# A change to a kernel

A Trainium2 kernel in raw Bass. Each change is traced through the code before it is run; then its result is given, and at the end why.

## The inputs

The reference program's inputs, by name, type and shape:

~~~text
x: float32 [6250, 256]
src: int32 [100000]
dst: int32 [100000]
edge_attr_64: float32 [100000, 64]
edge_weight: float32 [100000]
L0_gnn_ln_g: float32 [256]
L0_gnn_ln_b: float32 [256]
L0_gnn_Wq: float32 [256, 256]
L0_gnn_bq: float32 [256]
L0_gnn_Wk: float32 [256, 256]
L0_gnn_bk: float32 [256]
L0_gnn_Wv: float32 [256, 256]
L0_gnn_bv: float32 [256]
L0_gnn_Wo: float32 [256, 256]
L0_gnn_bo: float32 [256]
L0_gnn_Wdk: float32 [256, 64]
L0_gnn_bdk: float32 [256]
L0_gnn_Wdv: float32 [256, 64]
L0_gnn_bdv: float32 [256]
L0_ffn_Wr: float32 [256, 8]
L0_ffn_br: float32 [8]
L0_ffn_ln_g: float32 [8, 256]
L0_ffn_ln_b: float32 [8, 256]
L0_ffn_W1: float32 [8, 256, 1024]
L0_ffn_b1: float32 [8, 1024]
L0_ffn_W2: float32 [8, 1024, 256]
L0_ffn_b2: float32 [8, 256]
~~~

## The kernel

This version passes the check below. Parts that the changes do not touch are left out, as marked.

~~~python
import math
from contextlib import ExitStack
import concourse.bass as bass
from concourse import mybir
P = 128
N = 6250
E = 100000
D = 256
R = 64
NE = 8
HID = 1024
DC = D // P
KC = HID // P
NT = -(-N // P)
# ... lines 15 to 28 left out
MAX_IT = MAX_ITEMS // ITEMS_IT
FULL = ET // P
REST = ET - FULL * P
# ... lines 32 to 37 stand in the diff
BF16 = mybir.dt.bfloat16
F32R = mybir.dt.float32r
ALU = mybir.AluOpType
ACT = mybir.ActivationFunctionType
AX = mybir.AxisListType.X
def ds(start, size):
    return bass.ds(start, size)
def over_tiles(eng, count, body):
    for t in range(2):
        body(t, t, 0, False)
    with eng.Fori(1, count // 2) as i:
# ... lines 49 to 52 left out
def over_sevens(eng, body):
    for u in range(7):
        body(u, u, 0)
    with eng.Fori(1, NT // 7) as i:
        for u in range(7):
            body(7 * i + u, u, i)
def slot_free(eng, sem, n, per=1):
    if not (isinstance(n, int) and n == 0):
        eng.wait_ge(sem, n * per)
class Chain:
    def __init__(self, eng, sem):
        self.eng, self.sem, self.n = eng, sem, 0
    def __call__(self, ins):
        self.n += 1
        ins.then_inc(self.sem, 1)
        self.eng.wait_ge(self.sem, self.n)
def build_program(nc, a, out):
    ctx = ExitStack()
    with ctx:
        def dram(name, shape, dt=F32):
            return nc.dram_tensor(name, shape, dt, kind="Internal").ap()
        kv_table = dram("kv_table", [NT * P, 2 * D])
        res_table = dram("res_table", [NT * P, D])
        range_rows = dram("range_rows", [2, (FULL + 1) * P])
# ... lines 77 to 84 stand in the diff
            return in_use[-1]
        def next_phase():
            nc.clear_and_free_semaphores(in_use)
            in_use.clear()
            nc.all_engine_barrier()
        def outer(name, shape, dt=F32):
            return ctx.enter_context(nc.sbuf_tensor(name, shape, dt))
        ident = outer("ident", [P, P])
        iota_free = outer("iota_free", [P, P])
        iota_part = outer("iota_part", [P, 1])
        ones = outer("ones", [P, P])
        n_run = outer("n_run", [P, 2], I32)
        stats = outer("stats", [P, NT, 6])
        ln_s = outer("ln_s", [P, 8, NT])
        slot_i = outer("slot_i", [P, NT, 2], I32)
        w_top = outer("w_top", [P, NT, 2])
        expert_i = outer("expert_i", [1, SGS + 1], I32)
        bounds = outer("bounds", [1, NE + 2], I32)
        agg_room, q_room = ExitStack(), ExitStack()
        agg = agg_room.enter_context(nc.sbuf_tensor("agg", [P, NT * D], F32))[:, :]
        q_hi = q_room.enter_context(nc.sbuf_tensor("q_hi", [P, NT * D], F32R, side="right"))[:, :]
        q_lo = q_room.enter_context(nc.sbuf_tensor("q_lo", [P, NT * D], F32R, side="right"))[:, :]
        mean, var, rstd, rstd2, bias_r, bias_s, tmp_a, tmp_b = (ln_s[:, k, :] for k in range(8))
        def norm_scales(dve, act_sem, chain, sqrt_sem, step):
# ... lines 109 to 117 left out
            chain(dve.tensor_tensor(tmp_a, ev, od, ALU.subtract))
# ... lines 119 to 129 left out
            refine(rstd2, tmp_a)
            chain(dve.tensor_tensor(rstd2, rstd2, rstd, ALU.mult))
            chain(dve.scalar_tensor_tensor(out=bias_r, in0=mean, scalar=-1.0, in1=rstd, op0=ALU.mult, op1=ALU.mult))
            chain(dve.scalar_tensor_tensor(out=bias_s, in0=mean, scalar=-1.0, in1=rstd2, op0=ALU.mult, op1=ALU.mult))
# ... lines 134 to 137 left out
        with ExitStack() as s1:
            def sb(name, shape, dt=F32):
                return s1.enter_context(nc.sbuf_tensor(name, shape, dt))
            def ps(name, shape):
                return s1.enter_context(nc.psum_tensor(name, shape, F32))
# ... lines 143 to 185 left out
            block = s1.enter_context(nc.Block())
            G = NT // 7
            x_rows = a["x"].rearrange("(t p) d -> p t d", p=P)
            @block.sync
            def _(sp):
                for k in range(7):
                    sp.dma_start(xt[:, k * G:(k + 1) * G, :], x_rows[:, k * G:(k + 1) * G, :]).then_inc(s_x[k], 16)
                sp.dma_start(wqkv[:, :, :], a["wqkv_t"].rearrange("(c p) n -> p c n", p=P)).then_inc(s_w, 16)
                sp.dma_start(g_col[:, :], a["gnn_g"]).then_inc(s_w, 16)
                sp.dma_start(b_col[:, :], a["gnn_b"]).then_inc(s_w, 16)
                sp.dma_start(bias_in[:, :], a["bqkv"]).then_inc(s_bin, 16)
                def store(t, s, n, last):
                    sp.wait_ge(evacuated[s], 2 * (n + 1))
                    sp.dma_start(kv_table[ds(t * P, P), :], kv_out[:, s, :]).then_inc(kv_stored[s], 16)
                over_tiles(sp, NT, store)
                sp.wait_ge(kv_stored[0], 16 * (NT // 2 + 1))
                sp.wait_ge(kv_stored[1], 16 * (NT // 2))
            @block.gpsimd
            def _(pool):
                c = Chain(pool, s_const)
                c(pool.memset(ones[:, :], 1.0))
                c(pool.affine_select(out=ident[:, :], in_=ones[:, :], compare_op=ALU.is_equal, fill=0.0, base=0,
                                     pattern=[[-1, P]], channel_multiplier=1))
                c(pool.iota(iota_free[:, :], pattern=[[1, P]], base=0, channel_multiplier=0,
                            allow_small_or_imprecise_dtypes=True))
                c(pool.iota(iota_part[:, :], pattern=[[0, 1]], base=0, channel_multiplier=1,
                            allow_small_or_imprecise_dtypes=True))
# ... lines 213 to 223 left out
            def _(act):
                norm_roots(act, s_root, s_var)
                act.wait_ge(s_scales, 1)
                def normalise(t, s, n, last):
# ... lines 228 to 231 left out
                    act.activation(agg[:, ds(t * D, D)], agg[:, ds(t * D, D)], ACT.Identity,
                                   scale=tmp_a[:, ds(t, 1)], bias=bias_r[:, ds(t, 1)]).then_inc(res_made, 1)
                def round_turned(s, n):
# ... lines 235 to 238 left out
                    act.activation(turned_hi[:, s, :], tp[:, s, 0:D], ACT.Copy).then_inc(rounded[s], 1)
# ... lines 240 to 254 left out
            def _(dve):
# ... lines 256 to 279 left out
                def copy(s, n):
                    slot_free(dve, projected[s], n)
                    dve.wait_ge(rounded[s], n + 1)
                    dve.tensor_tensor(turned_lo[:, s, :], tp[:, s, 0:D], turned_hi[:, s, :].bitcast(F32),
                                      ALU.subtract).then_inc(copied[s], 1)
# ... lines 285 to 297 left out
            def _(pe):
# ... lines 299 to 329 left out
        with ExitStack() as s2:
            def sb(name, shape, dt=F32):
                return s2.enter_context(nc.sbuf_tensor(name, shape, dt))
# ... lines 333 to 391 left out
            def _(sp):
# ... lines 393 to 418 left out
            def _(pool):
                c = Chain(pool, s_pc2)
                pool.iota(iota_row[:, :], pattern=[[1, MAX_IT]], base=0, channel_multiplier=0,
                          allow_small_or_imprecise_dtypes=True).then_inc(s_iota, 1)
                pool.iota(j_col[:, :], pattern=[[0, 1]], base=-CH, channel_multiplier=1,
                          allow_small_or_imprecise_dtypes=True).then_inc(s_iota, 1)
                c(pool.memset(agg, 0.0))
                pool.wait_ge(s_count, 1)
                chunks = pool.value_load(n_run[0:1, 1:2], min_val=1, max_val=MAX_CH)
                with pool.Fori(0, chunks) as k:
                    pool.wait_ge(tiles_known, k + 1)
                    pool.sem_inc(gate_p, 1)
                    for row, name in ((src_g, "src"), (dst_g, "dst"), (ew_g, "edge_weight")):
                        pool.indirect_dma_start(row[0:CH, :], None, a[name],
                                                bass.IndirectOffsetOnAxis(ap=tab_i[0:CH, 0:1], axis=0)) \
                            .then_inc(gathered, 16)
            @block.vector
            def _(dve):
# ... lines 437 to 482 left out
                LINKS = 18
                with dve.Fori(0, chunks) as k:
                    done = 0
                    def link(ins):
                        nonlocal done
                        done += 1
                        ins.then_inc(s_link, 1)
                        dve.wait_ge(s_link, k * LINKS + done)
# ... lines 491 to 527 left out
                    for m in range(3):
                        ins = dve.tensor_copy(meta_out[:, :, m, :],
                                              meta_ps[:, m, 0:CH].rearrange("p (h u) -> p h u", u=U))
                    ins.then_inc(meta_copied, 1)
            @block.scalar
            def _(act):
                act.wait_ge(s_count, 1)
                chunks = act.value_load(n_run[0:1, 1:2], min_val=1, max_val=MAX_CH)
                with act.Fori(0, chunks) as k:
                    act.wait_ge(turn_ready, k + 1)
                    act.sem_inc(gate_a, 1)
                    act.activation(ew_turn[0:CH, :], ew_turn[0:CH, :], ACT.Sin, scale=-2.0 * math.pi,
                                   bias=half_pi[0:CH, 0:1]).then_inc(sin_made, 1)
            @block.tensor
            def _(pe):
                pe.wait_ge(s_spread, 1)
                pe.matmul(meta_ps[:, 0, 0:3 * P], ones[:, :], spread[:, :, :].rearrange("p m b -> p (m b)"),
                          start=True, stop=True).then_inc(s_by_block, 1)
                pe.wait_ge(s_count, 1)
                chunks = pe.value_load(n_run[0:1, 1:2], min_val=1, max_val=MAX_CH)
                with pe.Fori(0, chunks) as k:
                    pe.wait_ge(metas_made, 3 * k + 3)
                    for m in range(3):
                        mm = pe.transpose(meta_ps[:, m, 0:CH], metas[0:CH, m, :], ident[0:CH, 0:CH])
                    mm.then_inc(metas_turned, 1)
        next_phase()
        with ExitStack() as s3:
            def sb(name, shape, dt=F32):
                return s3.enter_context(nc.sbuf_tensor(name, shape, dt))
            def ps(name, shape):
                return s3.enter_context(nc.psum_tensor(name, shape, F32))
# ... lines 559 to 627 left out
            def done(eng, sems, at):
# ... lines 629 to 644 left out
            def _(sp):
# ... lines 646 to 648 left out
                def half_step(h, half):
# ... lines 650 to 658 left out
                    for p in range(PAIRS):
                        if p % 2 == 0:
                            group_done(sp, turned, half - 1, p // 2)
                            sp.dma_start(rel_in[:, p // 2, :],
                                         rel_rows[ds(half * U + 2 * p, 4), :].rearrange("u e -> (u e)")
                                         .unsqueeze(0).to_broadcast([P, 4 * P])).then_inc(rel_landed[p // 2], 16)
# ... lines 665 to 677 left out
            def _(pool):
                pool.wait_ge(s_w_parts, 4)
                pool.sem_inc(gate_pool, 1)
                pool.tensor_scalar(neg_part[:, :], iota_part[:, :], -1.0, None, ALU.mult).then_inc(s_npart, 1)
# ... lines 682 to 704 left out
            def _(act):
                act.wait_ge(s_wd, 48)
                act.activation(w_hi[:, :], w_in, ACT.Copy).then_inc(s_w_hi, 1)
                act.activation(b_hi.bitcast(F32R), b_in, ACT.Copy).then_inc(s_w_hi, 1)
# ... lines 709 to 717 left out
                def one_hots_t(half, g):
# ... lines 719 to 727 left out
                    act.activation(onehot_t[:, g, :], distance, ACT.Relu, bias=1.0,
                                   scale=-1.0).then_inc(onehot_t_made[g], 1)
# ... lines 730 to 756 left out
            def _(pe):
# ... lines 758 to 803 left out
            def _(dve):
                dve.wait_ge(s_w_hi, 2)
                dve.tensor_copy(ones_r[:, :], ones[0:2, :]).then_inc(s_w_parts, 1)
                dve.tensor_tensor(w_lo[:, :], w_in, w_hi[:, :].bitcast(F32), ALU.subtract).then_inc(s_w_parts, 1)
# ... lines 808 to 825 left out
                def one_hots(at):
                    h, half, p = at
                    if exists(half):
                        done(dve, factor_made, at)
                        done(dve, sum_made, before(h, half, p, 3))
                        for k in range(2):
                            ins = dve.tensor_scalar(onehot[:, p % 3, k, :], iota_free[:, :],
                                                    meta_in[:, h, 0, 2 * p + k:2 * p + k + 1],
                                                    factor[:, p % 3, k:k + 1], ALU.is_equal, ALU.mult)
                        ins.then_inc(onehot_made[p % 3], 1)
                def logits(h, half, p):
                    done(dve, q_made, (h, half, p))
                    done(dve, kv_made, (h, half, p))
                    for k in range(2):
                        kd = kv_in[:, 2 * p + k, 0:D]
                        ins = dve.tensor_tensor_reduce(kd, kd, q_ps[:, k, :], 1.0, 0.0, ALU.mult, ALU.add,
                                                       logit[:, p % 3, k:k + 1])
                    ins.then_inc(logit_made[p % 3], 1)
                def add(at):
                    h, half, p = at
                    if exists(half):
# ... lines 847 to 851 left out
                        done(dve, added, before(h, half, p, 1))
# ... lines 853 to 867 left out
        q_room.close()
        qx = ctx.enter_context(nc.sbuf_tensor("qx", [P, NT * D], F32, side="right"))[:, :]
        next_phase()
        with ExitStack() as s4:
            def sb(name, shape, dt=F32):
                return s4.enter_context(nc.sbuf_tensor(name, shape, dt))
            def ps(name, shape):
                return s4.enter_context(nc.psum_tensor(name, shape, F32))
# ... lines 876 to 896 left out
            block = s4.enter_context(nc.Block())
            G = NT // 7
            @block.sync
            def _(sp):
                sp.dma_start(wo[:, :, :], a["wo_t"].rearrange("(c p) n -> p c n", p=P)).then_inc(wo_landed, 16)
                sp.dma_start(bo[:, :], a["bo"].to_broadcast([P, D])).then_inc(bo_landed, 16)
                for k in range(7):
                    sp.dma_start(qx[:, k * G * D:(k + 1) * G * D].rearrange("p (t d) -> p t d", d=D),
                                 res_table[k * G * P:(k + 1) * G * P, :].rearrange("(t p) d -> p t d", p=P)) \
                        .then_inc(res_landed[k], 16)
            @block.gpsimd
            def _(pool):
                pool.wait_ge(bo_landed, 16)
                for k in range(7):
                    pool.wait_ge(res_landed[k], 16)
                    pool.sem_inc(gate4p, 1)
                    with pool.Fori(k * G, (k + 1) * G) as t:
                        pool.tensor_tensor(qx[:, ds(t * D, D)], qx[:, ds(t * D, D)], bo[:, :], ALU.add) \
                            .then_inc(res_biased, 1)
            @block.scalar
            def _(act):
                def stage(t, s, n, last):
                    slot_free(act, turned4[s], n)
                    act.sem_inc(gate4, 1)
                    act.activation(agg_in[:, s, :], agg[:, ds(t * D, D)], ACT.Copy).then_inc(staged[s], 1)
                over_tiles(act, NT, stage)
                norm_roots(act, s_root4, s_var4)
            @block.tensor
            def _(pe):
                pe.wait_ge(wo_landed, 16)
                def transposes(s, n):
                    slot_free(pe, copied4[s], n)
# ... lines 929 to 932 left out
                def product(t, s, n, last):
                    if not last:
                        transposes(1 - s, n + s)
                    slot_free(pe, x2_made[s], n)
# ... lines 937 to 944 left out
            def _(dve):
                c = Chain(dve, s_c4)
                def copy(s, n):
                    slot_free(dve, prod_made[s], n)
                    dve.wait_ge(turned4[s], n + 1)
                    dve.tensor_copy(agg_t[:, s, :], tp[:, s, 0:D]).then_inc(copied4[s], 1)
                def add(t, s, n, last):
# ... lines 952 to 955 left out
                    dve.tensor_tensor(qx[:, ds(t * D, D)], qx[:, ds(t * D, D)], prod[:, s, 0:D], ALU.add) \
                        .then_inc(x2_made[s], 1)
                    dve.wait_ge(x2_made[s], n + 1)
                    dve.bn_stats(stats[:, ds(t, 1), :].rearrange("p a b -> p (a b)"), qx[:, ds(t * D, D)]) \
                        .then_inc(stats_made, 1)
                copy(0, 0)
                over_tiles(dve, NT, add)
                dve.wait_ge(stats_made, NT)
# ... lines 964 to 975 stand in the diff
            z_t = sb("z_t", [P, 2, D])
            tri = sb("tri", [P, P])
# ... lines 978 to 983 stand in the diff
            work = sb("work", [P, NT, NE])
            cum = sb("cum", [P, NE, NT])
            cmp = sb("cmp", [P, NE, NT])
            over = sb("over", [1, SGS + 1, NE - 1])
# ... lines 988 to 992 left out
            base = sb("base", [P, NE])
            slot_f = sb("slot_f", [P, NT, 2])
            expert_f = sb("expert_f", [1, SGS + 1])
# ... lines 996 to 1001 left out
            filled = named("filled")
# ... lines 1003 to 1012 left out
            const5 = named("const5")
            s_c5 = named("s_c5")
            block = s5.enter_context(nc.Block())
            @block.sync
            def _(sp):
                sp.dma_start(wr[:, :, :], a["wr"].rearrange("(c p) e -> p c e", p=P)).then_inc(wr_landed, 16)
                sp.dma_start(br[:, :], a["br"].to_broadcast([P, NE])).then_inc(wr_landed, 16)
                sp.wait_ge(zero_made, 1)
# ... lines 1021 to 1031 stand in the diff
                c = Chain(pool, const5)
                c(pool.affine_select(out=tri[:, :], in_=ones[:, :], compare_op=ALU.is_gt, fill=0.0, base=0,
                                     pattern=[[1, P]], channel_multiplier=-1))
                c(pool.iota(down[:, :], pattern=[[-1, NE]], base=NE, channel_multiplier=0,
                            allow_small_or_imprecise_dtypes=True))
# ... lines 1037 to 1042 stand in the diff
                def norm(t, s, n, last):
                    slot_free(act, turned5[s], n)
                    act.sem_inc(gate5, 1)
                    act.activation(z[:, s, :], qx[:, ds(t * D, D)], ACT.Identity, scale=rstd[:, ds(t, 1)],
                                   bias=bias_r[:, ds(t, 1)]).then_inc(z_made[s], 1)
                over_tiles(act, NT, norm)
                act.wait_ge(gap_made, 1)
                act.activation(m2[:, :], m2[:, :], ACT.Exp).then_inc(exp_made, 1)
            @block.tensor
            def _(pe):
                pe.wait_ge(wr_landed, 32)
                def transposes(s, n):
                    slot_free(pe, copied5[s], n)
                    pe.wait_ge(z_made[s], n + 1)
                    for k in range(DC):
                        mm = pe.transpose(tp[:, s, k * P:(k + 1) * P], z[:, s, k * P:(k + 1) * P], ident[:, :])
                    mm.then_inc(turned5[s], 1)
                def logits(t, s, n, last):
                    if not last:
                        transposes(1 - s, n + s)
                    pe.wait_ge(copied5[s], n + 1)
                    o = lg_ps[:, ds(t * NE, NE)]
                    for k in range(DC):
                        mm = pe.matmul(o, z_t[:, s, k * P:(k + 1) * P], wr[:, k, :], start=(k == 0),
                                       stop=(k == DC - 1))
                    mm.then_inc(lg_made[s], 1)
# ... lines 1069 to 1075 stand in the diff
            @block.vector
            def _(dve):
                c = Chain(dve, s_c5)
                def copy(t, s, n, last):
                    slot_free(dve, lg_made[s], n)
                    dve.wait_ge(turned5[s], n + 1)
                    dve.tensor_copy(z_t[:, s, :], tp[:, s, 0:D]).then_inc(copied5[s], 1)
# ... lines 1083 to 1089 stand in the diff
                down_b = down[:, :].unsqueeze(1).to_broadcast([P, NT, NE])
                def wide(v):
                    return v[:, :].unsqueeze(2).to_broadcast([P, NT, NE])
                def best(m, hot):
                    c(dve.tensor_reduce(m[:, :], lg[:, :, :], AX, ALU.max))
                    c(dve.tensor_tensor(work[:, :, :], lg[:, :, :], wide(m), ALU.is_ge))
# ... lines 1096 to 1098 left out
                best(m1, hot1)
                c(dve.scalar_tensor_tensor(out=lg[:, :, :], in0=hot1[:, :, :], scalar=-3.0e38, in1=lg[:, :, :],
                                           op0=ALU.mult, op1=ALU.add))
                best(m2, hot2)
                c(dve.tensor_tensor(work[:, :, :], hot1[:, :, :], hot2[:, :, :], ALU.add))
                dve.sem_inc(hot_made, 1)
                c(dve.tensor_tensor(m2[:, :], m2[:, :], m1[:, :], ALU.subtract))
                dve.sem_inc(gap_made, 1)
                dve.wait_ge(exp_made, 1)
# ... lines 1108 to 1113 stand in the diff
                    c(dve.tensor_tensor_scan(cum[:, e, :], ones[:, 0:NT], tot[:, :, e], 0.0, ALU.mult, ALU.add))
                c(dve.tensor_tensor(cmp[:, :, :], cum[:, :, NT - 1:NT].to_broadcast([P, NE, NT]),
                                    rows[:, :].unsqueeze(1).to_broadcast([P, NE, NT]), ALU.is_gt))
# ... lines 1117 to 1119 left out
                c(dve.tensor_tensor(base[:, :], end[:, :], n_groups[:, :], ALU.subtract))
                c(dve.tensor_scalar(base[:, :], base[:, :], float(G256), None, ALU.mult))
                c(dve.tensor_tensor(work[:, :, :], cum[:, :, :].rearrange("p e t -> p t e"), tot, ALU.subtract))
                c(dve.tensor_tensor(work[:, :, :], work[:, :, :],
                                    rank[:, 0:NT * NE].rearrange("p (t e) -> p t e", e=NE), ALU.add))
                c(dve.tensor_tensor(work[:, :, :], work[:, :, :],
                                    base[:, :].unsqueeze(1).to_broadcast([P, NT, NE]), ALU.add))
                for k, hot in enumerate((hot1, hot2)):
                    c(dve.tensor_tensor(hot[:, :, :], hot[:, :, :], work[:, :, :], ALU.mult))
                    c(dve.tensor_reduce(slot_f[:, :, k], hot[:, :, :], AX, ALU.add))
                c(dve.tensor_copy(slot_i[:, :, :], slot_f[:, :, :]))
                c(dve.tensor_tensor(over[:, :, :], numbers[0:1, :].unsqueeze(2).to_broadcast([1, SGS + 1, NE - 1]),
                                    end[0:1, 0:NE - 1].unsqueeze(1).to_broadcast([1, SGS + 1, NE - 1]), ALU.is_ge))
# ... lines 1133 to 1136 left out
                c(dve.tensor_copy(bounds[:, :], bounds_f[:, :]))
        next_phase()
        raw_room = ctx.enter_context(ExitStack())
        def late(name, shape, dt=F32):
            return raw_room.enter_context(nc.sbuf_tensor(name, shape, dt))
# ... lines 1142 to 1148 left out
        def load_weights(eng, e, landed):
            for m, name in enumerate(("w1", "w2")):
                eng.dma_start(raw[m][:, :].rearrange("p (c n) -> p c n", c=(DC, KC)[m]),
                              a[name][ds(e, 1)].rearrange("a (c p) n -> p (a c) n", p=P)).then_inc(landed, 16)
        def flat_parts(s):
# ... lines 1154 to 1169 stand in the diff
                    sp.dma_start(tile, a[name]).then_inc(small_landed, 16)
                sp.dma_start(b2_rows[:, :], a["b2"].to_broadcast([P, NE * D])).then_inc(small_landed, 16)
                for e in range(2):
# ... lines 1173 to 1179 stand in the diff
                for e in range(2):
                    dve.wait_ge(first_landed, 32 * e + 32)
                    for m, (hi, lo) in enumerate(flat_parts(e)):
                        c(dve.tensor_copy(hi, raw[m][:, :]))
                        c(dve.tensor_tensor(lo, raw[m][:, :], hi.bitcast(F32), ALU.subtract))
            @block.scalar
            def _(act):
# ... lines 1187 to 1201 stand in the diff
                                                xn[:, s, :], None).then_inc(scattered[s], 16)
                over_sevens(pool, scatter)
                for s in range(7):
                    pool.wait_ge(scattered[s], 32 * (NT // 7))
        next_phase()
        with ExitStack() as s7:
            def sb(name, shape, dt=F32):
# ... lines 1209 to 1215 stand in the diff
            h = sb("h", [P, KC, G256])
            h_hi = sb("h_hi", [P, KC, G256], F32R)
            h_lo = sb("h_lo", [P, KC, G256], F32R)
            y = sb("y", [P, 2, D])
            warm = sb("warm", [P, 1])
            xt_ps = ps("xt_ps", [P, DC, G256])
            h_ps = ps("h_ps", [P, KC, G256])
            y_ps = ps("y_ps", [P, 2, 512])
            BANKS = KC // 2
            raw_landed = named("raw_landed")
            weights_split = named("weights_split")
# ... lines 1227 to 1232 left out
            gelu_made = named("gelu_made")
            h_rounded = named("h_rounded")
# ... lines 1235 to 1241 stand in the diff
            def groups(eng):
                return eng.value_load(bounds[0:1, NE + 1:NE + 2], min_val=1, max_val=SGS)
            def expert(eng, g):
                return eng.value_load(expert_i[0:1, ds(g, 1)], min_val=0, max_val=NE - 1)
# ... lines 1246 to 1291 stand in the diff
                def turn(g):
                    pe.wait_ge(xs_landed, 16 * g + 16)
                    for k in range(2):
                        for c in range(DC):
                            mm = pe.transpose(xt_ps[:, c, k * P:(k + 1) * P], xs[:, k, c * P:(c + 1) * P], ident[:, :])
                    mm.then_inc(x_turned, 1)
                def layer1(g, s):
                    pe.wait_ge(x_split, g + 1)
                    for j in range(KC):
# ... lines 1301 to 1304 left out
                        for i, (w, x, c) in enumerate(parts):
# ... lines 1306 to 1309 left out
                def layer2(g, s):
                    pe.wait_ge(y_taken, g + 1)
                    for j in range(KC):
# ... lines 1313 to 1315 left out
                        for k in range(2):
                            for i, (x, w) in enumerate(parts):
                                mm = pe.matmul(y_ps[:, k, 0:D], x[:, j, k * P:(k + 1) * P], w[:, j, :],
                                               start=(j == 0 and i == 0), stop=(j == KC - 1 and i == 2))
                    mm.then_inc(y_made, 1)
                turn(0)
                with pe.Fori(0, NE // 2) as pair:
                    for s in range(2):
                        e = 2 * pair + s
                        pe.wait_ge(weights_split, 4 * e + 4)
                        pe.sem_inc(gate7p, 1)
                        first = pe.value_load(bounds[0:1, ds(e + 1, 1)], min_val=0, max_val=SGS)
                        end = pe.value_load(bounds[0:1, ds(e + 2, 1)], min_val=0, max_val=SGS)
                        with pe.Fori(first, end) as g:
# ... lines 1330 to 1332 left out
            def _(act):
                def round_x(g):
                    act.wait_ge(xe_made, DC * g + DC)
                    act.sem_inc(gate7a, 1)
                    act.activation(x_hi[:, :, :], xe[:, :, :], ACT.Copy).then_inc(x_rounded, 1)
# ... lines 1338 to 1340 left out
                with act.Fori(0, n) as g:
                    e = expert(act, g)
                    act.wait_ge(y_made, g + 1)
                    act.sem_inc(gate7a, 1)
                    for b in range(BANKS):
# ... lines 1346 to 1352 left out
                        act.activation(h_hi[:, 2 * b:2 * b + 2, :], h[:, 2 * b:2 * b + 2, :], ACT.Copy) \
                            .then_inc(h_rounded, 1)
                    round_x(g + 1)
# ... lines 1356 to 1361 stand in the diff
                        dve.tensor_scalar(xe[:, c, :], xt_ps[:, c, :], gains[:, ds(e * DC + c, 1)],
                                          offs[:, ds(e * DC + c, 1)], ALU.mult, ALU.add).then_inc(xe_made, 1)
                def split_x(g):
# ... lines 1365 to 1446 stand in the diff
    import numpy as np
    import concourse.bacc as bacc
    from concourse.bass_utils import run_bass_kernel_spmd
    def padded(v, rows, fill=0):
        v = np.asarray(v)
        return np.concatenate([v, np.full((rows - v.shape[0],) + v.shape[1:], fill, v.dtype)])
# ... lines 1453 to 1488 left out
~~~

## The check

Each version is built for the chip and then run in the instruction-level simulator with its race detector on. The run must end, and the outputs must be finite and agree with the reference within bounds. A version can fail by a data race, a semaphore race, a deadlock, NaN or inf, wrong values, a read of memory that it has not written, or a refusal by the build. The simulator fills memory that was never written with NaN and refuses most reads of bytes that still belong to an earlier tile.

## Change 1, to the kernel above

~~~diff
--- before.py
+++ after.py
@@ -32,6 +32,8 @@
 G256 = 2 * P
 SGS = (2 * NT * P + NE * G256) // G256
 ZERO_FILLS = -(-2 * (SGS + 2) // 7)
+XW = D + 16
+DUMP = NT * P
 assert NT % 7 == 0
 F32 = mybir.dt.float32
 I32 = mybir.dt.int32
@@ -77,8 +79,8 @@
         meta_cols = dram("meta_cols", [MAX_ITEMS // U, P, 3 * U])
         rel_rows = dram("rel_rows", [MAX_ITEMS, P], BF16)
         item_tab = dram("item_tab", [2, MAX_ITEMS], I32)
-        slot_x = dram("slot_x", [(SGS + 2) * G256, D])
-        slot_y = dram("slot_y", [SGS * G256, D])
+        slot_x = dram("slot_x", [(SGS + 2) * G256, XW])
+        acc = dram("acc", [NT * P + P, D])
         in_use = []
         def named(name):
             in_use.append(nc.alloc_semaphore(name))
@@ -964,12 +966,13 @@
                 norm_scales(dve, s_root4, c, s_var4, 0)
         next_phase()
         agg_room.close()
+        tags = ctx.enter_context(nc.sbuf_tensor("tags", [P, NT, XW - D], F32))
         with ExitStack() as s5:
             def sb(name, shape, dt=F32):
                 return s5.enter_context(nc.sbuf_tensor(name, shape, dt))
             def ps(name, shape):
                 return s5.enter_context(nc.psum_tensor(name, shape, F32))
-            zero = sb("zero", [P, 7 * D])
+            zero = sb("zero", [P, 7 * XW])
             wr = sb("wr_sb", [P, DC, NE])
             br = sb("br_sb", [P, NE])
             z = sb("z", [P, 2, D])
@@ -978,6 +981,7 @@
             down = sb("down", [P, NE])
             rows = sb("rows", [P, NT])
             numbers = sb("numbers", [P, SGS + 1])
+            ids = sb("ids", [P, NT])
             lg = sb("lg", [P, NT, NE])
             hot1 = sb("hot1", [P, NT, NE])
             hot2 = sb("hot2", [P, NT, NE])
@@ -1021,11 +1025,8 @@
                 for k in range(ZERO_FILLS):
                     n = min(7, 2 * (SGS + 2) - 7 * k)
                     sp.dma_start(slot_x[7 * k * P:(7 * k + n) * P, :].rearrange("(p r) d -> p (r d)", p=P),
-                                 zero[:, 0:n * D]).then_inc(filled, 16)
-                for k in range(NT, SGS):
-                    sp.dma_start(slot_y[k * G256:(k + 1) * G256, :].rearrange("(p r) d -> p (r d)", p=P),
-                                 zero[:, 0:2 * D]).then_inc(filled, 16)
-                sp.wait_ge(filled, 16 * (ZERO_FILLS + SGS - NT))
+                                 zero[:, 0:n * XW]).then_inc(filled, 16)
+                sp.wait_ge(filled, 16 * ZERO_FILLS)
             @block.gpsimd
             def _(pool):
                 pool.memset(zero[:, :], 0.0).then_inc(zero_made, 1)
@@ -1037,6 +1038,8 @@
                 c(pool.iota(rows[:, :], pattern=[[G256, NT]], base=0, channel_multiplier=0,
                             allow_small_or_imprecise_dtypes=True))
                 c(pool.iota(numbers[:, :], pattern=[[1, SGS + 1]], base=0, channel_multiplier=0,
+                            allow_small_or_imprecise_dtypes=True))
+                c(pool.iota(ids[:, :], pattern=[[P, NT]], base=0, channel_multiplier=1,
                             allow_small_or_imprecise_dtypes=True))
             @block.scalar
             def _(act):
@@ -1069,7 +1072,7 @@
                 transposes(0, 0)
                 over_tiles(pe, NT, logits)
                 pe.wait_ge(hot_made, 1)
-                pe.wait_ge(const5, 4)
+                pe.wait_ge(const5, 5)
                 both = work[:, :, :].rearrange("p t e -> p (t e)")
                 pe.matmul(rank[:, 0:NT * NE], tri[:, :], both, start=True, stop=True)
                 pe.matmul(total[:, 0:NT * NE], ones[:, :], both, start=True, stop=True).then_inc(ranks_made, 1)
@@ -1083,7 +1086,7 @@
                 over_tiles(dve, NT, copy)
                 dve.wait_ge(lg_made[0], NT // 2 + 1)
                 dve.wait_ge(lg_made[1], NT // 2)
-                dve.wait_ge(const5, 4)
+                dve.wait_ge(const5, 5)
                 dve.wait_ge(wr_landed, 32)
                 c(dve.tensor_tensor(lg[:, :, :], lg_ps[:, 0:NT * NE].rearrange("p (t e) -> p t e", e=NE),
                                     br[:, :].unsqueeze(1).to_broadcast([P, NT, NE]), ALU.add))
@@ -1108,6 +1111,13 @@
                 c(dve.tensor_scalar(m1[:, :], m2[:, :], 1.0, None, ALU.add))
                 c(dve.reciprocal(w_top[:, :, 0], m1[:, :]))
                 c(dve.tensor_tensor(w_top[:, :, 1], m2[:, :], w_top[:, :, 0], ALU.mult))
+                c(dve.memset(tags[:, :, :], 0.0))
+                c(dve.tensor_copy(tags[:, :, NE], ids[:, :]))
+                c(dve.tensor_tensor(tags[:, :, 0:NE], hot1[:, :, :],
+                                    w_top[:, :, 0:1].to_broadcast([P, NT, NE]), ALU.mult))
+                c(dve.tensor_tensor(lg[:, :, :], hot2[:, :, :],
+                                    w_top[:, :, 1:2].to_broadcast([P, NT, NE]), ALU.mult))
+                c(dve.tensor_tensor(tags[:, :, 0:NE], tags[:, :, 0:NE], lg[:, :, :], ALU.add))
                 dve.wait_ge(ranks_made, 1)
                 tot = total[:, 0:NT * NE].rearrange("p (t e) -> p t e", e=NE)
                 for e in range(NE):
@@ -1154,16 +1164,18 @@
             return [[v[:, :, :].rearrange("p c n -> p (c n)") for v in pair]
                     for pair in ((w1_hi[s], w1_lo[s]), (w2_hi[s], w2_lo[s]))]
         with ExitStack() as s6:
-            xn = s6.enter_context(nc.sbuf_tensor("xn", [P, 7, D], F32))
+            xn = s6.enter_context(nc.sbuf_tensor("xn", [P, 7, XW], F32))
             slot_s = s6.enter_context(nc.sbuf_tensor("slot_s", [P, 7, 2], I32))
             xn_made = [named(f"xn_made{k}") for k in range(7)]
             scattered = [named(f"scattered{k}") for k in range(7)]
             first_landed = named("first_landed")
             small_landed = named("small_landed")
             first_split = named("first_split")
+            out_set = named("out_set")
             gate6a = named("gate6a")
             gate6p = named("gate6p")
             block = s6.enter_context(nc.Block())
+            G = NT // 7
             @block.sync
             def _(sp):
                 for tile, name in ((gains[:, :], "ffn_g"), (offs[:, :], "ffn_b"), (b1_cols[:, :], "b1")):
@@ -1173,7 +1185,12 @@
                     if e:
                         sp.wait_ge(first_split, 4)
                     load_weights(sp, e, first_landed)
+                for k in range(7):
+                    sp.dma_start(acc[k * G * P:(k + 1) * G * P, :].rearrange("(t p) d -> p t d", p=P),
+                                 qx[:, k * G * D:(k + 1) * G * D].rearrange("p (t d) -> p t d", d=D)) \
+                        .then_inc(out_set, 16)
                 sp.wait_ge(small_landed, 64)
+                sp.wait_ge(out_set, 16 * 7)
             @block.vector
             def _(dve):
                 c = Chain(dve, first_split)
@@ -1187,15 +1204,17 @@
                 def norm(t, s, n):
                     slot_free(act, scattered[s], n, 32)
                     act.sem_inc(gate6a, 1)
-                    act.activation(xn[:, s, :], qx[:, ds(t * D, D)], ACT.Identity, scale=rstd2[:, ds(t, 1)],
+                    act.activation(xn[:, s, 0:D], qx[:, ds(t * D, D)], ACT.Identity, scale=rstd2[:, ds(t, 1)],
                                    bias=bias_s[:, ds(t, 1)]).then_inc(xn_made[s], 1)
+                    act.activation(xn[:, s, D:XW], tags[:, ds(t, 1), :].rearrange("p a k -> p (a k)"), ACT.Copy) \
+                        .then_inc(xn_made[s], 1)
                     act.activation(slot_s[:, s, :], slot_i[:, ds(t, 1), :].rearrange("p a k -> p (a k)"), ACT.Copy) \
                         .then_inc(xn_made[s], 1)
                 over_sevens(act, norm)
             @block.gpsimd
             def _(pool):
                 def scatter(t, s, n):
-                    pool.wait_ge(xn_made[s], 2 * n + 2)
+                    pool.wait_ge(xn_made[s], 3 * n + 3)
                     pool.sem_inc(gate6p, 1)
                     for k in range(2):
                         pool.indirect_dma_start(slot_x, bass.IndirectOffsetOnAxis(ap=slot_s[:, s, k:k + 1], axis=0),
@@ -1209,7 +1228,14 @@
                 return s7.enter_context(nc.sbuf_tensor(name, shape, dt))
             def ps(name, shape):
                 return s7.enter_context(nc.psum_tensor(name, shape, F32))
-            xs = sb("xs", [P, 2, D])
+            xs = sb("xs", [P, 2, XW])
+            raw_tags = sb("raw_tags", [P, 2, XW - D])
+            gate_of = sb("gate_of", [P, 2])
+            row_of = sb("row_of", [P, 2])
+            live = sb("live", [P, 2])
+            dump = sb("dump", [P, 1])
+            row_i = sb("row_i", [P, 2], I32)
+            weighed = sb("weighed", [P, 2, D])
             xe = sb("xe", [P, DC, G256])
             x_hi = sb("x_hi", [P, DC, G256], F32R)
             x_lo = sb("x_lo", [P, DC, G256], F32R)
@@ -1235,7 +1261,11 @@
             h_split = named("h_split")
             y_made = named("y_made")
             y_taken = named("y_taken")
-            y_stored = named("y_stored")
+            y_added = named("y_added")
+            out_stored = named("out_stored")
+            tags_taken = named("tags_taken")
+            y_weighed = named("y_weighed")
+            s_link7 = named("s_link7")
             gate7p, gate7a, gate7w = named("gate7p"), named("gate7a"), named("gate7w")
             gate7d, gate7s = named("gate7d"), named("gate7s")
             block = s7.enter_context(nc.Block())
@@ -1246,46 +1276,58 @@
             @block.gpsimd
             def _(pool):
                 pool.sem_inc(weights_split, 8)
+                def bound(i):
+                    return pool.value_load(bounds[0:1, i:i + 1], min_val=0, max_val=SGS)
                 def split(e, s):
-                    freed = pool.value_load(bounds[0:1, ds(e, 1)], min_val=0, max_val=SGS)
-                    pool.wait_ge(weights_split, 4 * e)
-                    pool.sem_inc(gate7w, 1)
-                    load_weights(pool, e, raw_landed)
-                    pool.wait_ge(y_made, freed + 1)
+                    pool.wait_ge(y_made, bound(e) + 1)
                     pool.sem_inc(gate7w, 1)
                     pool.wait_ge(raw_landed, 32 * e - 32)
-                    pool.sem_inc(gate7w, 1)
                     for m, (hi, lo) in enumerate(flat_parts(s)):
                         pool.tensor_copy(hi, raw[m][:, :]).then_inc(weights_split, 1)
                         pool.wait_ge(weights_split, 4 * e + (2 * m + 1))
-                        pool.sem_inc(gate7w, 1)
                         pool.tensor_tensor(lo, raw[m][:, :], hi.bitcast(F32), ALU.subtract) \
                             .then_inc(weights_split, 1)
-                with pool.Fori(1, NE // 2) as k:
-                    for s in range(2):
-                        split(2 * k + s, s)
+                def scatter(e):
+                    with pool.Fori(bound(e + 1), bound(e + 2)) as g:
+                        pool.wait_ge(y_weighed, g + 1)
+                        pool.sem_inc(gate7w, 1)
+                        for k in range(2):
+                            pool.indirect_dma_start(acc, bass.IndirectOffsetOnAxis(ap=row_i[:, k:k + 1], axis=0),
+                                                    weighed[:, k, :], None, compute_op=ALU.add) \
+                                .then_inc(y_added, 16)
+                load_weights(pool, 2, raw_landed)
+                scatter(0)
+                for e in range(2, NE):
+                    split(e, e % 2)
+                    if e + 1 < NE:
+                        pool.wait_ge(weights_split, 4 * e + 4)
+                        load_weights(pool, e + 1, raw_landed)
+                    scatter(e - 1)
+                scatter(NE - 1)
             @block.sync
             def _(sp):
-                sp.sem_inc(y_stored, 16)
                 def load(g):
                     sp.dma_start(xs[:, :, :], slot_x[ds(g * G256, G256), :].rearrange("(k p) d -> p k d", p=P)) \
                         .then_inc(xs_landed, 16)
                 load(0)
                 sp.wait_ge(x_turned, 1)
+                sp.wait_ge(tags_taken, 1)
                 load(1)
                 n = groups(sp)
                 with sp.Fori(0, n) as g:
                     sp.wait_ge(x_turned, g + 2)
                     sp.sem_inc(gate7s, 1)
+                    sp.wait_ge(tags_taken, g + 2)
+                    sp.sem_inc(gate7s, 1)
                     load(g + 2)
-                    sp.wait_ge(y_taken, g + 2)
-                    sp.sem_inc(gate7s, 1)
-                    sp.dma_start(slot_y[ds(g * G256, G256), :].rearrange("(k p) d -> p k d", p=P), y[:, :, :]) \
-                        .then_inc(y_stored, 16)
-                sp.wait_ge(y_stored, 16 * n + 16)
-                sp.sem_inc(gate7s, 1)
                 sp.wait_ge(xs_landed, 16 * n + 32)
                 sp.sem_inc(gate7s, 1)
+                sp.wait_ge(y_added, 32 * n)
+                sp.sem_inc(gate7s, 1)
+                for k in range(7):
+                    rows = slice(k * (NT // 7) * P, (k + 1) * (NT // 7) * P)
+                    sp.dma_start(out[rows, :], acc[rows, :]).then_inc(out_stored, 16)
+                sp.wait_ge(out_stored, 16 * 7)
             @block.tensor
             def _(pe):
                 pe.sem_inc(y_made, 1)
@@ -1356,6 +1398,14 @@
             @block.vector
             def _(dve):
                 dve.sem_inc(y_taken, 1)
+                links = Chain(dve, s_link7)
+                LINKS = 6
+                def take_tags():
+                    dve.tensor_copy(raw_tags[:, :, :], xs[:, :, D:XW]).then_inc(tags_taken, 1)
+                links(dve.tensor_scalar(dump[:, :], iota_part[:, :], float(DUMP), None, ALU.add))
+                def read_tags(link, e):
+                    link(dve.tensor_copy(gate_of[:, :].unsqueeze(2), raw_tags[:, :, ds(e, 1)]))
+                    link(dve.tensor_scalar(row_of[:, :], raw_tags[:, :, NE], dump[:, 0:1], None, ALU.subtract))
                 def norm_x(g, e):
                     dve.wait_ge(x_turned, g + 1)
                     for c in range(DC):
@@ -1365,82 +1415,48 @@
                     dve.wait_ge(x_rounded, g + 1)
                     dve.tensor_tensor(x_lo[:, :, :], xe[:, :, :], x_hi[:, :, :].bitcast(F32), ALU.subtract) \
                         .then_inc(x_split, 1)
-                norm_x(0, expert(dve, 0))
+                first_expert = expert(dve, 0)
+                norm_x(0, first_expert)
+                take_tags()
+                dve.wait_ge(tags_taken, 1)
+                read_tags(links, first_expert)
                 split_x(0)
                 n = groups(dve)
-                with dve.Fori(0, n) as g:
+                def group(g):
                     following = expert(dve, g + 1)
+                    done = 0
+                    def link(ins):
+                        nonlocal done
+                        done += 1
+                        ins.then_inc(s_link7, 1)
+                        dve.wait_ge(s_link7, g * LINKS + (links.n + done))
                     for b in range(BANKS):
                         if b == 2:
                             norm_x(g + 1, following)
+                            take_tags()
                         dve.wait_ge(h_rounded, BANKS * g + (b + 1))
                         dve.tensor_tensor(h_lo[:, 2 * b:2 * b + 2, :], h[:, 2 * b:2 * b + 2, :],
                                           h_hi[:, 2 * b:2 * b + 2, :].bitcast(F32), ALU.subtract) \
                             .then_inc(h_split, 1)
                     split_x(g + 1)
                     e = expert(dve, g)
-                    dve.wait_ge(y_stored, 16 * g + 16)
                     dve.wait_ge(y_made, g + 2)
                     dve.tensor_tensor(y[:, :, :], y_ps[:, :, 0:D],
                                       b2_rows[:, ds(e * D, D)].unsqueeze(1).to_broadcast([P, 2, D]), ALU.add) \
                         .then_inc(y_taken, 1)
-        next_phase()
-        raw_room.close()
-        with ExitStack() as s8:
-            yg = s8.enter_context(nc.sbuf_tensor("yg", [P, 7, 2, D], F32))
-            o = s8.enter_context(nc.sbuf_tensor("o", [P, 7, D], F32))
-            half_o = s8.enter_context(nc.sbuf_tensor("half_o", [P, 7, D], F32))
-            slot_g = s8.enter_context(nc.sbuf_tensor("slot_g", [P, 7, 2], I32))
-            slots_ready = [named(f"slots_ready{k}") for k in range(7)]
-            y_back = [[named(f"y_back{k}{j}") for j in range(2)] for k in range(7)]
-            halved = [named(f"halved{k}") for k in range(7)]
-            o_made = [named(f"o_made{k}") for k in range(7)]
-            o_stored = [named(f"o_stored{k}") for k in range(7)]
-            gate8a = named("gate8a")
-            gate8p = named("gate8p")
-            block = s8.enter_context(nc.Block())
-            @block.scalar
-            def _(act):
-                def fix_slots(t, s, n):
+                    slot_free(dve, y_added, g, 32)
+                    link(dve.scalar_tensor_tensor(out=live[:, :], in0=gate_of[:, :], scalar=0.0, in1=row_of[:, :],
+                                                  op0=ALU.is_gt, op1=ALU.mult))
+                    link(dve.tensor_scalar(row_i[:, :], live[:, :], dump[:, 0:1], None, ALU.add))
+                    dve.wait_ge(y_taken, g + 2)
                     for k in range(2):
-                        slot_free(act, y_back[s][k], n, 16)
-                    act.sem_inc(gate8a, 1)
-                    act.activation(slot_g[:, s, :], slot_i[:, ds(t, 1), :].rearrange("p a k -> p (a k)"), ACT.Copy) \
-                        .then_inc(slots_ready[s], 1)
-                over_sevens(act, fix_slots)
-            @block.gpsimd
-            def _(pool):
-                def gather(t, s, n):
-                    slot_free(pool, o_made[s], n)
-                    pool.sem_inc(gate8p, 1)
-                    pool.wait_ge(slots_ready[s], n + 1)
-                    pool.sem_inc(gate8p, 1)
-                    for k in range(2):
-                        pool.indirect_dma_start(yg[:, s, k, :], None, slot_y,
-                                                bass.IndirectOffsetOnAxis(ap=slot_g[:, s, k:k + 1], axis=0)) \
-                            .then_inc(y_back[s][k], 16)
-                over_sevens(pool, gather)
-            @block.vector
-            def _(dve):
-                def combine(t, s, n):
-                    slot_free(dve, o_stored[s], n, 16)
-                    for k, (src_t, dst_t, made) in enumerate(((qx[:, ds(t * D, D)], half_o[:, s, :], halved[s]),
-                                                              (half_o[:, s, :], o[:, s, :], o_made[s]))):
-                        dve.wait_ge(y_back[s][k], 16 * n + 16)
-                        dve.scalar_tensor_tensor(out=dst_t, in0=yg[:, s, k, :],
-                                                 scalar=w_top[:, ds(t, 1), k:k + 1].rearrange("p a k -> p (a k)"),
-                                                 in1=src_t, op0=ALU.mult, op1=ALU.add).then_inc(made, 1)
-                        if k == 0:
-                            dve.wait_ge(halved[s], n + 1)
-                over_sevens(dve, combine)
-            @block.sync
-            def _(sp):
-                def store(t, s, n):
-                    sp.wait_ge(o_made[s], n + 1)
-                    sp.dma_start(out[ds(t * P, P), :], o[:, s, :]).then_inc(o_stored[s], 16)
-                over_sevens(sp, store)
-                for s in range(7):
-                    sp.wait_ge(o_stored[s], 16 * (NT // 7))
+                        link(dve.tensor_scalar(weighed[:, k, :], y[:, k, :], gate_of[:, k:k + 1], None, ALU.mult))
+                    dve.sem_inc(y_weighed, 1)
+                    read_tags(link, following)
+                    assert done == LINKS
+                group(0)
+                with dve.Fori(1, n) as g:
+                    group(g)
 def kernel(x, src, dst, edge_attr_64, edge_weight, L0_gnn_ln_g, L0_gnn_ln_b, L0_gnn_Wq, L0_gnn_bq, L0_gnn_Wk,
            L0_gnn_bk, L0_gnn_Wv, L0_gnn_bv, L0_gnn_Wo, L0_gnn_bo, L0_gnn_Wdk, L0_gnn_bdk, L0_gnn_Wdv, L0_gnn_bdv,
            L0_ffn_Wr, L0_ffn_br, L0_ffn_ln_g, L0_ffn_ln_b, L0_ffn_W1, L0_ffn_b1, L0_ffn_W2, L0_ffn_b2):
~~~

### Trace

1. The diff, hunk by hunk.
 - Constants: `XW = D + 16` = 272; `DUMP = NT * P` = 6272.
 - DRAM: `slot_x` rows widen to 272; `slot_y` goes; `acc` has 6272 + 128 = 6400 rows.
 - Phase 5: `tags` [P,49,16], a wider `zero`, `ids`, fewer fills, `const5` 5, and five DVE links that build `tags`.
 - Phase 6: `xn` widens, a third `xn_made` increment, `qx` stored to `acc`, `out_set`.
 - Phase 7 tiles: `raw_tags`, `gate_of`, `row_of`, `live`, `dump`, `row_i`, `weighed`; new semaphores `y_added`, `tags_taken`, `y_weighed`, `s_link7`, `out_stored`.
 - Phase 7 streams: Pool splits weights and scatter-adds into `acc`; SP copies `acc` to `out`; DVE reads tags and weighs `y`. Phase 8 is removed.

2. Fills. SGS = (12544 + 2048)/256 = 57, so `slot_x` has 59·256 rows and ZERO_FILLS = ceil(118/7) = 17. At k = 16, n = 6. Each fill moves n·272 floats per partition from `zero`, which holds 7·272. Every slot byte, tag columns included, is written before phase 6, and the wait is 272 = 16·17. Closed.

3. Tags. Does `hot1` still hold one-hots? The new links precede `hot = hot * work`, and `lg` has no later printed use. `ids` is p + 128t, guarded by the fifth `const5`. Columns 0..7 hold the gate per expert, column 8 the row number, the rest 0 by memset. Chain waits separate every dependent pair.

4. Phase 6. Each `norm` increments `xn_made` three times, and `scatter` waits for 3n + 3: 3 at n = 0, 21 at n = 6. Slot reuse waits for 32n on `scattered[s]`. SP stores 7 blocks of 7·128 = 896 rows, so `acc` rows 0..6271 are written, and it waits for `out_set` 112 before the barrier. Rows 6272..6399 receive no store here.

5. Space in phase 7 per partition: `qx` 50176, raw 16384, eight weight tiles 65536, `b2_rows` 8192, three `h` tiles 24576, `tags` 3136, and about 18 KB of other tiles. The sum is near 186 KB against about 208 KiB usable. No pressure.

6. Pool weights. `weights_split` starts at 8. For e = 2, `raw_landed` 32 is required after `load_weights(pool, 2, ...)`. The conversions pass 9 and 11, then 12 permits the load of expert 3. e = 3 waits for 64; e = 7 waits for 192. Raw tiles are not overwritten before their split ends. `bound(e) + 1` on `y_made` means that expert e − 2 has finished with the weight slot.

7. Can this order deadlock? `scatter(0)` needs `y_weighed` of expert 0's groups, and experts 0 and 1 have weights from phase 6. `split(2)` follows, so PE may start expert 2. `scatter(1)` precedes `split(3)`, and needs only expert 1 finished. DVE's wait for `y_added` in expert 2 is met by `scatter(1)` and then by `scatter(2)`, which comes after `split(3)`; that split needs only expert 1's products. No cycle.

8. `xs` and tags. SP needs both `x_turned` and `tags_taken` at 1 before `load(1)`, and at g + 2 before `load(g + 2)`. DVE takes tags after `norm_x` waits for `x_turned`, which PE raises only after `xs_landed`. At g = 0, `tags_taken` becomes 2 and allows `load(2)`; at g = n − 1 it becomes n + 1 and allows `load(n + 1)`. The final 16n + 32 matches n + 2 loads.

9. Is `raw_tags` read too early at the end of a group? There is no `tags_taken` wait on DVE inside `group`. However `dve.wait_ge(y_taken, g + 2)` waits for a later DVE instruction; the Trainium skill's PSUM page calls VectorE's queue strict FIFO, and its page on the vector engine says that a semaphore removes the pending hazard. The copy is therefore finished before `read_tags(link, following)`. The next overwrite comes after those linked reads.

10. Link counts. `links` reaches 3 (one for `dump`, two for tags). A group makes 1 + 1 + 2 + 2 = 6 links. Group 0 ends at 9, group 1 waits for 10..15, group 56 would end at 345. `weighed` and `row_i` for g are written after `y_added` ≥ 32g, so both DMAs of g − 1 have landed. SP's final 32n covers all adds.

11. Row arithmetic. For a live slot, `row_of` = id − (6272 + p), `live` keeps it, and `row_i` returns id. For an empty slot the gate is 0, `live` is 0 and `row_i` = 6272 + p. The values are exact in fp32. Within one expert a token occurs once, so live rows in a group are distinct.

12. Who writes the dump rows before they are read? An expert whose count is no multiple of 256 leaves empty slots in its last group. Example: a remainder of 100 leaves slots 100..255, so k = 0 targets rows 6372..6399 and k = 1 targets rows 6272..6399. The DMA has `compute_op=ALU.add`. The Trainium skill's DMA page states that an accumulate reads its destination and writes it later. The only earlier stores to `acc` end at row 6271 (step 4). The first such add reads never-written bytes, which the simulator fills with NaN, and writes NaN back to the dump row.

13. Does that NaN reach `out`? SP copies rows 0..6271 only, so the result stays finite. What remains is whether the read itself is refused; the check lists reads of unwritten memory as failures.

14. Are the k = 0 and k = 1 adds disjoint? In the example partitions 100..127 name the same dump row in both, issued back to back with no wait between. The same DMA page warns that overlapping accumulates need a semaphore wait. That is an actual overlap, although its lost sums are never used; it depends on a remainder below 128, likely for some expert among eight. Scatters into `slot_x` were also unordered but named distinct rows.

15. Weighing. Live results, semaphores, space and ordering hold. The riskiest accesses are the dump rows of `acc`: the unwritten read occurs with any partial group, the overlapping adds only with a remainder below 128. Neither spoils `out`, so a pass remains possible if the simulator examines neither. The forecast is a failure on the unwritten dump rows, with the race second.

Verdict before the run: it reads memory that it has not written, or goes out of bounds (chance of passing: 45 in 100).

### Result

The version failed with a data race.

~~~text
RaceCondition: Single-core race (core 0)
READ(acc) without proper synchronization with prior op WRITE(acc) that updates y_added to 240, but this READ only waited on y_added >= 224 since its last clear or decrement (1411 increments before that are not counted). Both are SDMA packets (numbered per (queue, engine) ring, over the whole run, in the order their producers registered them): prior is packet #1002 on SWDGE queue 0 (qPoolDynamic) engine 8; current is packet #1003 on SWDGE queue 0 (qPoolDynamic) engine 8: same ring (engine 8), but no packet from #1002 up to (not including) #1003 carries DMB, and a bit on the later packet itself  [cut]
Prior Instruction I-5368 :  PL DMACopy out=[dt.float32@acc_set:[[256, 6400], [1, 256]]] in=[dt.float32@weighed_set:[[512, 128], [1, 256]], dt.int32@row_i_set:[[2, 128], [1, 1]], R[Pool_last_index_5366]] queue=qPoolDynamic mode=Copy oob_is_err=True cce_op=AluOpType.add single_packet=False ant_dge_precooked=False  update:S[y_added]+=16
Current Instruction I-5371 :  PL DMACopy out=[dt.float32@acc_set:[[256, 6400], [1, 256]]] in=[dt.float32@weighed_set+256:[[512, 128], [1, 256]], dt.int32@row_i_set+1:[[2, 128], [1, 1]], R[Pool_last_index_5369]] queue=qPoolDynamic mode=Copy oob_is_err=True cce_op=AluOpType.add single_packet=False ant_dge_precooked=False  update:S[y_added]+=16
~~~

## Trying a fix

Step 14 found it: for group 7 `y_weighed` carries only `y_added` >= 224, while I-5368 (k = 0) ends at 240 and I-5371 (k = 1) reads the shared dump rows of `acc`. A wait for 32g + 16 can separate them; a fill can write step 12's unwritten rows.

~~~diff
--- before.py
+++ after.py
@@ -1027,5 +1027,6 @@
                     sp.dma_start(slot_x[7 * k * P:(7 * k + n) * P, :].rearrange("(p r) d -> p (r d)", p=P),
                                  zero[:, 0:n * XW]).then_inc(filled, 16)
-                sp.wait_ge(filled, 16 * ZERO_FILLS)
+                sp.dma_start(acc[DUMP:DUMP + P, :], zero[:, 0:D]).then_inc(filled, 16)
+                sp.wait_ge(filled, 16 * (ZERO_FILLS + 1))
             @block.gpsimd
             def _(pool):
@@ -1293,4 +1294,7 @@
                         pool.sem_inc(gate7w, 1)
                         for k in range(2):
+                            if k:
+                                pool.wait_ge(y_added, 32 * g + 16)
+                                pool.sem_inc(gate7w, 1)
                             pool.indirect_dma_start(acc, bass.IndirectOffsetOnAxis(ap=row_i[:, k:k + 1], axis=0),
                                                     weighed[:, k, :], None, compute_op=ALU.add) \
~~~

Before the second add, all increments through the first add are counted, 240 at g = 7, and none of the second add's can be among them. The earlier group is covered by DVE's wait for 32g. The fill writes the dump rows before the phase barrier; its count is 16 · 18 = 288. No space is added, and the new wait needs only an add already issued. Later experts' ordering remains the main risk. Chance of passing: 77 in 100.

The patched version passed the check.

The run confirms that the wait ends the reported race and that the later experts' ordering passes, though the patched version was not run on a chip. It does not prove that the first try's fill was needed, because no run had the wait without it. The wait cures the fault with more order than needed: it also gives up the overlap of the two adds in groups whose rows are all live and distinct. Separate dump rows for k = 0 and k = 1 would be another place to mend.

## Why change 1 failed

The Trainium skill's DMA page decides the case: an accumulate reads its destination and writes it later, and a DMA on the same queue is not held back by the earlier write, so a wait must stand between two adds that name the same bytes. Before the change SP stored distinct `slot_y` rows and the gathers only read them. On a chip an add may be lost, but only in dump rows, because live rows in a group are distinct and DVE's wait for 32g covers the earlier groups; `out` copies only rows 0..6271.

The trace in hindsight. Step 14 reached the reported fault. Step 15 ranked it second, behind a failure on the unwritten dump rows, which steps 12 and 13 had raised. That forecast assumed, unchecked, that the simulator stops on such a read. The check does list a read of unwritten memory as a failure, as step 13 says, but the means named there is the NaN fill; refusal is stated for bytes of an earlier tile. NaN in rows from 6272 up cannot reach `out[rows, :]`, as step 13 itself found. The message reports a race and no unwritten read.

Step 14 is right that the lost sums are never used, but the check fails on any data race, whatever becomes of the bytes. The unordered pair in the Pool loop and the shared `dump[:, 0:1]` were printed. Whether some group has fewer than 128 live slots depends on the routing data, so before the run the overlap could not be certain; the message, with the repair that passed, indicates that group 7 was such a group.

To carry over. When padding entries of a scatter-add are sent to dummy rows, check that DMAs in flight together never name the same dummy row, even if its contents are discarded. A race there fails this check, and one queue does not order a later read after an earlier write.
